# A change to a kernel

A Trainium2 kernel in raw Bass. Each change is traced through the code before it is run; then its result is given, and at the end why.

## The inputs

The reference program's inputs, by name, type and shape:

~~~text
x: float32 [12500, 64]
src: int32 [200000]
dst: int32 [200000]
edge_attr_32: float32 [200000, 32]
edge_type_8: int32 [200000]
edge_weight1: float32 [200000, 1]
L0_gnn_W1n: float32 [64, 128]
L0_gnn_b1n: float32 [128]
L0_gnn_W2n: float32 [128, 64]
L0_gnn_b2n: float32 [64]
L0_gnn_W1e: float32 [32, 64]
L0_gnn_b1e: float32 [64]
L0_gnn_W2e: float32 [64, 64]
L0_gnn_b2e: float32 [64]
L0_gnn_res_w: float32 [1]
L0_gnn_dp_scale: float32 [1]
L0_gnn_gamma: float32 [64]
L0_gnn_beta: float32 [64]
L1_gnn_weight: float32 [4, 64, 64]
L1_gnn_w_comp: float32 [8, 4]
L1_gnn_h_bias: float32 [64]
~~~

## The kernel

This version passes the check below. Parts that the changes do not touch are left out, as marked.

~~~python
import concourse.bass as bass
from concourse import mybir
from contextlib import ExitStack
def kernel_body(
    nc: bass.Bass,
    x: bass.AP,
    src: bass.AP,
    dst: bass.AP,
    edge_attr: bass.AP,
    edge_type: bass.AP,
    edge_weight: bass.AP,
    W1n: bass.AP,
# ... lines 13 to 27 left out
):
    f32 = mybir.dt.float32
    bf16 = mybir.dt.bfloat16
    i32 = mybir.dt.int32
    ALU = mybir.AluOpType
    ACT = mybir.ActivationFunctionType
    AX = mybir.AxisListType
    P = 128
    N, F = x.shape
    E, DE = edge_attr.shape
    R, B = w_comp.shape
    H = W1n.shape[1]
    SLOPE, EPS = 0.1, 1e-5
    assert F == 64 and H == P and DE * 4 == P and B == 4 and 2 * F == P
    NB = -(-N // P)
    LAST_ROWS = N - (NB - 1) * P
    PAIRS = NB // 2
    assert NB == 2 * PAIRS and PAIRS % 2 == 1
    J = 4
    ST = P * J
    FULL = E // ST
    TAIL_P = (E - FULL * ST) // J
    assert TAIL_P * J == E - FULL * ST and 0 < TAIL_P < P
    GROUP = 5
    BODY = 2 * GROUP
    BODIES = FULL // BODY
    assert FULL == BODY * BODIES
    TILES = FULL + 1
    AHEAD = 3
    RC = FULL // P
    R_REST = FULL - RC * P
    node_table = nc.dram_tensor("node_table", (NB * P, F), f32, kind="Internal").ap()
    node_table2 = nc.dram_tensor("node_table2", (NB * P, F), f32, kind="Internal").ap()
    def grouped(a):
        return a[0 : FULL * ST].rearrange("(g s p j) -> g p s j", s=GROUP, p=P, j=J)
    def rest(a):
        return a[FULL * ST : E].rearrange("(p j) -> p j", j=J)
    weight_flat = edge_weight.rearrange("e o -> (e o)")
    attr_groups = edge_attr[0 : FULL * ST, :].rearrange("(g s p j) k -> g p s (j k)", s=GROUP, p=P, j=J)
    attr_rest = edge_attr[FULL * ST : E, :].rearrange("(p j) k -> p (j k)", j=J)
    ctx = ExitStack()
    with ctx:
        def sb(name, shape, dt=f32):
            return ctx.enter_context(nc.sbuf_tensor(name, shape, dt))
        def pb(name, shape, dt=f32):
            return ctx.enter_context(nc.psum_tensor(name, shape, dt))
# ... lines 74 to 81 stand in the diff
        work_i = work[:, :].bitcast(i32)
        at_w = 2 * J * B * F
        is_rel = work[:, at_w : at_w + GROUP * J * R].rearrange("p (e r) -> p e r", r=R)
        at_w += GROUP * J * R
        coef_terms = work[:, at_w : at_w + GROUP * J * B * R].rearrange("p (e b r) -> p e b r", b=B, r=R)
        at_w += GROUP * J * B * R
        onehot_x = work[:, at_w : at_w + J * P].rearrange("p (j n) -> p j n", j=J)
        at_w += J * P
        onehot = work[:, at_w : at_w + 2 * J * P].rearrange("p (r j n) -> p r j n", r=2, j=J)
        dst_rows = work_i[:, 0 : RC * ST].rearrange("p (c e) -> p c e", c=RC)
        dst_rows_r = work_i[0:R_REST, RC * ST : (RC + 1) * ST]
        dst_rows_t = work_i[0:1, (RC + 1) * ST : (RC + 1) * ST + TAIL_P * J]
        at_w = (RC + 2) * ST
        b2e_parts = work[0:1, at_w : at_w + 3 * J * F // 2].bitcast(bf16).rearrange(
            "o (t j f) -> o t j f", t=3, j=J)
        rows = sb("rows", [P, BODY, J, F])
# ... lines 98 to 115 stand in the diff
        b1n_c = sb("b1n_c", [H, 1])
        b1n_low = sb("b1n_low", [H, 1])
        b2n_r = sb("b2n_r", [P, F])
        W1e_d = sb("W1e_d", [P, 2, P])
        W2e_d = sb("W2e_d", [P, P])
        b1e_c = sb("b1e_c", [P, 1])
        b1e_low = sb("b1e_low", [P, 1])
# ... lines 123 to 125 left out
        b2e_3 = sb("b2e_3", [3, J * F], bf16)
        ones_3 = sb("ones_3", [3, P], bf16)
# ... lines 128 to 133 left out
        basis = sb("basis", [P, 2, F])
        wcomp_r = sb("wcomp_r", [P, R, B])
        RCH = RC + 2
# ... lines 137 to 156 stand in the diff
        s_pool = sem("s_pool")
        s_zero = sem("s_zero")
        s_b2e = sem("s_b2e")
        s_b2e3 = sem("s_b2e3")
        s_setup = sem("s_setup")
        s_spans = sem("s_spans")
        s_bcast = sem("s_bcast")
        s_control = sem("s_control")
        s_dve = sem("s_dve")
# ... lines 166 to 181 left out
        gathered = [[sem(f"gathered{l}_{u}") for u in range(BODY)] for l in range(2)]
        transposed = sem("transposed")
        attr_copied = sem("attr_copied")
        mm1_done = sem("mm1_done")
        low_ready = sem("low_ready")
        hid_ready = sem("hid_ready")
# ... lines 188 to 199 stand in the diff
        x_scattered = [sem(f"x_scattered{l}") for l in range(2)]
        x_added = [sem(f"x_added{l}") for l in range(2)]
        centered = sem("centered")
        squared = sem("squared")
        var_ready = sem("var_ready")
        std_ready = sem("std_ready")
# ... lines 206 to 210 left out
        def tile_of(i, u):
            return i * BODY + u
        def slot_of(u):
            return u % BODY
        def half_of(u):
            return (u % BODY) // GROUP
        def uses(i, u):
            return i + (u // BODY) + 1
        def const_loads(sp):
# ... lines 220 to 224 left out
            ld(W1n_d[0:F, 0, :], W1n)
            ld(W1n_d[F:P, 1, :], W1n)
            ld(W2n_s[:], W2n)
            ld(b1n_c[:], b1n.rearrange("(p o) -> p o", o=1))
            ld(b2n_r[:], b2n.rearrange("(o f) -> o f", o=1).to_broadcast([P, F]))
            for pr in range(2):
                for h in range(2):
                    at = (2 * pr + h) * DE
                    ld(W1e_d[at : at + DE, pr, h * F : h * F + F], W1e)
            ld(W2e_d[0:F, 0:F], W2e)
            ld(W2e_d[F:P, F:P], W2e)
            b1e_v = b1e.rearrange("(p o) -> p o", o=1)
            ld(b1e_c[0:F, :], b1e_v)
            ld(b1e_c[F:P, :], b1e_v)
            ld(b2e_f[:], b2e.rearrange("(o f) -> o f", o=1))
            ld(gamma_r[:], gamma.rearrange("(o f) -> o f", o=1).to_broadcast([P, F]))
            ld(beta_r[:], beta.rearrange("(o f) -> o f", o=1).to_broadcast([P, F]))
            ld(hbias_r[:], h_bias.rearrange("(o f) -> o f", o=1).to_broadcast([P, F]))
            ld(res_c[:], res_w.rearrange("(o f) -> o f", o=1).to_broadcast([P, 1]))
            ld(dp_c[:], dp_scale.rearrange("(o f) -> o f", o=1).to_broadcast([P, 1]))
            ld(basis[:], rel_basis.rearrange("(q b) i o -> (b i) q o", q=2))
# ... lines 246 to 251 left out
        NODE_STORES = PAIRS // 2 + 1
        MID_STORES = CHUNKS
        ALL_GATHERS = 16 * J
        @block.sync
        def _(sp):
# ... lines 257 to 262 left out
            sp.dma_start(x_sb[:, cut : NB - 1, :], x_main[:, cut:, :]).then_inc(s_rows, 16)
            sp.dma_start(x_sb[0:LAST_ROWS, NB - 1, :], x[(NB - 1) * P : N, :]).then_inc(s_rows, 16)
# ... lines 265 to 274 left out
            sp.dma_start(b2e_3[:], b2e_parts.rearrange("o t j f -> o t (j f)")).then_inc(s_b2e3, 16)
            def load_group(l, h, g):
# ... lines 277 to 282 left out
                if l == 0:
                    sp.dma_start(attr[:, h, :, :], attr_groups[g]).then_inc(attr_loaded[h], 16)
# ... lines 285 to 291 left out
            def load_tail(l):
                sp.dma_start(src_ix[0:TAIL_P, 0, 0:J], rest(src)).then_inc(src_loaded[l][0], 16)
                sp.dma_start(dst_ix[0:TAIL_P, 0, 0:J], rest(dst)).then_inc(dst_loaded[l][0], 16)
                if l == 0:
                    sp.dma_start(attr[0:TAIL_P, 0, 0, :], attr_rest).then_inc(attr_loaded[0], 16)
                else:
                    sp.dma_start(etype[0:TAIL_P, 0, 0:J], rest(edge_type)).then_inc(type_loaded[0], 16)
                    sp.dma_start(enorm[0:TAIL_P, 0, 0:J], rest(weight_flat)).then_inc(norm_loaded[0], 16)
            def layer_loads(l):
                with sp.Fori(0, BODIES - 1) as i:
                    for h in range(2):
                        sp.wait_ge(msg_ready[l], i * BODY + (h + 1) * GROUP)
                        load_group(l, h, i * 2 + (2 + h))
                sp.wait_ge(msg_ready[l], (BODIES - 1) * BODY + GROUP)
# ... lines 306 to 308 left out
            table_v = node_table[0 : (NB - 2) * P, :].rearrange("(i b p) f -> i p b f", b=4, p=P)
            with sp.Fori(0, PAIRS // 2) as i:
                sp.wait_ge(node_out, i * 2 + 2)
                sp.dma_start(table_v[i], xt_all[:, bass.ds(i * 4, 4), :]).then_inc(table_ready, 16)
            sp.wait_ge(node_out, PAIRS)
            sp.dma_start(
                node_table[(NB - 2) * P :, :].rearrange("(b p) f -> p b f", p=P), xt_all[:, NB - 2 :, :]
            ).then_inc(table_ready, 16)
            layer_loads(0)
            sp.wait_ge(msg_ready[0], TILES)
# ... lines 319 to 327 left out
            for c in range(CHUNKS2):
                sp.wait_ge(normed2, c + 1)
                lo, hi = c * CH2, min((c + 1) * CH2, NB - 1)
# ... lines 331 to 333 left out
            sp.dma_start(out[(NB - 1) * P : N, :], x_sb[0:LAST_ROWS, NB - 1, :]).then_inc(s_out, 16)
            sp.wait_ge(s_out, 16 * (CHUNKS2 + 1))
        @block.gpsimd
        def _(pool):
            nc.gpsimd.memset(W1n_d[:], 0.0).then_inc(s_zero, 1)
            nc.gpsimd.memset(W1e_d[:], 0.0).then_inc(s_zero, 1)
# ... lines 340 to 347 stand in the diff
            ).then_inc(s_pool, 1)
            nc.gpsimd.memset(ones_3[:], 1.0).then_inc(s_pool, 1)
            def stage(q, k):
                pool.wait_ge(s_rows, 16 * 5)
                nc.gpsimd.tensor_copy(
                    x_pair[:, k, :], x_sb[:, bass.ds(q * 2, 2), :].rearrange("p b f -> p (b f)")
# ... lines 354 to 363 left out
            nc.gpsimd.memset(acc0[:], 0.0).then_inc(s_pool, 1)
            nc.gpsimd.memset(acc1[:], 0.0).then_inc(s_pool, 1)
            def gather(l, i, u, slot_used=None):
                table = (node_table, node_table2)[l]
                if slot_used is not None:
                    pool.wait_ge(msg_ready[l], slot_used)
                if (u % GROUP) == 0:
                    pool.wait_ge(src_loaded[l][half_of(u)], uses(i, u) * 16)
                pool.sem_inc(gathers_begun, 1)
                for j in range(J):
                    col = (u % GROUP) * J + j
                    nc.gpsimd.indirect_dma_start(
                        rows[:, slot_of(u), j, :], None, table,
                        bass.IndirectOffsetOnAxis(ap=src_ix[:, half_of(u), col : col + 1], axis=0),
                    ).then_inc(gathered[l][slot_of(u)], 16)
            for l in range(2):
                ready, count = ((table_ready, 16 * NODE_STORES), (table2_ready, 16 * MID_STORES))[l]
                pool.wait_ge(ready, count)
                for u in range(BODY):
                    gather(l, 0, u)
                with pool.Fori(1, BODIES) as i:
                    for u in range(BODY):
                        gather(l, i, u, i * BODY + (u + 1 - BODY))
                gather(l, BODIES, 0, FULL + 1 - BODY)
        @block.scalar
        def _(act):
            act.wait_ge(s_const, 16 * CONST_LOADS)
            nc.scalar.mul(b1n_low[:], b1n_c[:], SLOPE).then_inc(s_setup, 1)
            nc.scalar.mul(b1e_low[:], b1e_c[:], SLOPE).then_inc(s_setup, 1)
            act.wait_ge(s_setup, 2)
            def node_copy(q):
                act.wait_ge(node_T, q + 1)
                nc.scalar.copy(attrT[:], ps_T[:]).then_inc(node_copied, 1)
# ... lines 397 to 403 stand in the diff
                for k in range(2):
                    node_copy(i * 2 + (k + 1))
                    node_lower(i * 2 + k, k)
            node_lower(PAIRS - 1, 0)
            def edge_copy(i, u):
                act.wait_ge(transposed, tile_of(i, u) + 1)
                nc.scalar.copy(attrT[:], ps_T[:]).then_inc(attr_copied, 1)
# ... lines 411 to 426 stand in the diff
            for u in range(BODY + 1):
                step(BODIES - 1, u)
            def square(k, count, cols):
                act.wait_ge(centered, count)
                nc.scalar.activation(work[:, cols], acc0[:, :, :].rearrange("p b f -> p (b f)")[:, cols],
# ... lines 432 to 438 stand in the diff
            for c in range(CHUNKS):
                for norm in range(2):
                    n += 1
                    cols, blocks = chunk(c, CH)
                    square(0, n, cols)
                    root(n, blocks)
            for c in range(CHUNKS2):
                n += 1
                cols, blocks = chunk(c, CH2)
                square(0, n, cols)
                root(n, blocks)
        @block.vector
        def _(dve):
            steps = [0]
            def link(ins):
# ... lines 454 to 461 stand in the diff
            link(nc.vector.tensor_tensor(scale_c[:], res_c[:], dp_c[:], ALU.mult))
            rest_of = b2e_f
            for t in range(3):
                part = b2e_parts[:, t, :, :]
                link(nc.vector.tensor_copy(part, rest_of[:].rearrange("o (j f) -> o j f", j=1).to_broadcast([1, J, F])))
                if t < 2:
                    link(nc.vector.tensor_copy(b2e_up[:], b2e_parts[:, t, 0, :]))
                    link(nc.vector.tensor_tensor(b2e_res[:], rest_of[:], b2e_up[:], ALU.subtract))
                    rest_of = b2e_res
            dve.sem_inc(s_b2e, 1)
            dve.wait_ge(s_rows, 16 * 5)
            for v, op in enumerate((ALU.min, ALU.max)):
# ... lines 474 to 493 stand in the diff
                nc.vector.tensor_tensor(
                    xt_all[:, bass.ds(q * 2, 2), :],
                    ps_o[k][:, 0 : 2 * F].rearrange("p (b f) -> p b f", b=2),
                    b2n_r[:].rearrange("p (o f) -> p o f", o=1).to_broadcast([P, 2, F]),
                    ALU.add,
                ).then_inc(node_out, 1)
            dve.wait_ge(s_b2e3, 16)
            node_hidden(0, 0)
            with dve.Fori(0, PAIRS // 2) as i:
                for k in range(2):
# ... lines 504 to 512 stand in the diff
                s = tile_of(i, u)
                nc.vector.tensor_tensor(
                    rel[:, h, :, :],
                    dst_ix[:, h, :].rearrange("p (s j) -> p s j", j=J),
# ... lines 517 to 610 stand in the diff
                return slice(c * n * F, (c + 1) * n * F), slice(c * n, (c + 1) * n)
            def by_block(ap, n):
                return ap.rearrange("p (b f) -> p b f", f=F)
            def over_features(ap, n):
                return ap.rearrange("p (b o) -> p b o", o=1).to_broadcast([P, n, F])
            def over_blocks(ap, n):
                return ap.rearrange("p (o f) -> p o f", o=1).to_broadcast([P, n, F])
            def center(c, n):
                cols, bl = blocks_of(c, n)
                o = by_block(o_all[:, cols], n)
                link(nc.vector.tensor_reduce(mean[:, bl], o, axis=AX.X, op=ALU.add))
                link(nc.vector.tensor_scalar(mean[:, bl], mean[:, bl], 1.0 / F, None, ALU.mult))
                nc.vector.tensor_tensor(o, o, over_features(mean[:, bl], n), ALU.subtract).then_inc(centered, 1)
            def variance(c, n, count):
                cols, bl = blocks_of(c, n)
                dve.wait_ge(squared, count)
                link(nc.vector.tensor_reduce(var[:, bl], by_block(work[:, cols], n), axis=AX.X, op=ALU.add))
                nc.vector.tensor_scalar(var[:, bl], var[:, bl], 1.0 / F, EPS, ALU.mult, ALU.add).then_inc(
                    var_ready, 1
                )
# ... lines 631 to 644 stand in the diff
                n_norm += 1
                variance(c, CH, n_norm)
                link(by_std(o, c, CH, n_norm, o))
                link(nc.vector.tensor_tensor(o, o, over_blocks(gamma_r[:], CH), ALU.mult))
                link(nc.vector.tensor_tensor(o, o, over_blocks(beta_r[:], CH), ALU.add))
                link(nc.vector.tensor_tensor(o_all[:, cols], o_all[:, cols], x_all[:, cols], ALU.add))
# ... lines 651 to 653 left out
                by_std(o, c, CH, n_norm, by_block(x_all[:, cols], CH)).then_inc(normed, 1)
            def coefficients(i, u, rows_p=P, cols=GROUP * J):
                h = half_of(u)
                dve.wait_ge(type_loaded[h], uses(i, u) * 16)
                link_l(nc.vector.tensor_tensor(
                    is_rel,
                    etype[:, h, :].rearrange("p (e o) -> p e o", o=1).to_broadcast([P, GROUP * J, R]),
                    iota_f[:].rearrange("p (o r) -> p o r", o=1).to_broadcast([P, GROUP * J, R]),
                    ALU.is_equal))
                dve.wait_ge(norm_loaded[h], uses(i, u) * 16)
                link_l(nc.vector.tensor_tensor(
                    is_rel, is_rel,
                    enorm[:, h, :].rearrange("p (e o) -> p e o", o=1).to_broadcast([P, GROUP * J, R]),
                    ALU.mult))
                link_l(nc.vector.tensor_tensor(
                    coef_terms,
# ... lines 670 to 677 stand in the diff
                ins.then_inc(s_link, 1)
# ... lines 679 to 685 stand in the diff
                    scaled[:, ring, :, :, :],
                    rows[:, slot_of(u), :, :].rearrange("p j (o f) -> p j o f", o=1).to_broadcast([P, J, B, F]),
                    coef[:, h, at : at + J, :].rearrange("p j (b o) -> p j b o", o=1).to_broadcast([P, J, B, F]),
                    ALU.mult,
                ).then_inc(msg_ready[1], 1)
            def prepare1(i, u, tail=False):
                if tail:
                    relative_tail(1)
                    coefficients(i, u)
# ... lines 695 to 717 stand in the diff
                o = by_block(o_all[:, cols], CH2)
                dve.wait_ge(transformed, c + 1)
                nc.vector.tensor_tensor(
                    o, by_block(ps_o[c % 2][:, 0 : CH2 * F], CH2), over_blocks(hbias_r[:], CH2), ALU.add
                ).then_inc(bias_added, 1)
                dve.wait_ge(bias_added, c + 1)
                link(nc.vector.scalar_tensor_tensor(
                    o_all[:, cols], o_all[:, cols], 0.0, x_all[:, cols], ALU.max, ALU.add))
                center(c, CH2)
                n_norm += 1
                variance(c, CH2, n_norm)
# ... lines 729 to 735 stand in the diff
                    rows_c = (P, R_REST, 1)[max(0, c - RC + 1)]
                    at = FULL if c == RCH - 1 else c * P
                    last = nc.tensor.matmul(
                        ps_agg[v][:, at : at + rows_c],
                        spans[0:rows_c, c, v : v + 1].to_broadcast([rows_c, P]),
                        ident[0:rows_c, 0:rows_c], start=True, stop=True,
                    )
            last.then_inc(s_bcast, 1)
            def node_transpose(q, k):
                pe.wait_ge(node_staged, q + 1)
                nc.tensor.transpose(ps_T[:], x_pair[:, k, :], ident[:]).then_inc(node_T, 1)
            def node_first(q, k):
# ... lines 748 to 754 stand in the diff
                pe.wait_ge(node_hid, q + 1)
                for b in range(2):
                    last = nc.tensor.matmul(
                        ps_o[k][:, b * F : (b + 1) * F], hid[:, k, b * P : (b + 1) * P], W2n_s[:],
                        start=True, stop=True,
                    )
                last.then_inc(node_mm2, 1)
# ... lines 762 to 777 left out
            further, k_reg, x_done = (pe.alloc_register(f"pe_{n}") for n in ("further", "k", "x_done"))
            def attr_transpose(i, u):
                if u % GROUP == 0:
                    pe.wait_ge(attr_loaded[half_of(u)], uses(i, u) * 16)
                nc.tensor.transpose(ps_T[:], attr[:, half_of(u), u % GROUP, :], ident[:]).then_inc(
                    transposed, 1
                )
            def edge_first(i, u):
# ... lines 786 to 802 stand in the diff
            def sum_by_target(l, hot, bank, ring):
# ... lines 804 to 810 stand in the diff
                    for j in range(J):
                        last = nc.tensor.matmul(
                            bank[:, pr * P : (pr + 1) * P],
                            scaled[:, ring, j, 2 * pr : 2 * pr + 2, :].rearrange("p b f -> p (b f)"),
# ... lines 815 to 841 stand in the diff
            pe.wait_ge(node_out, PAIRS)
# ... lines 843 to 861 stand in the diff
                    pe.wait_ge(bias_added, c - 1)
# ... lines 863 to 869 stand in the diff
_INS = ['x', 'src', 'dst', 'edge_attr_32', 'edge_type_8', 'edge_weight1', 'L0_gnn_W1n', 'L0_gnn_b1n', 'L0_gnn_W2n',
        'L0_gnn_b2n', 'L0_gnn_W1e', 'L0_gnn_b1e', 'L0_gnn_W2e', 'L0_gnn_b2e', 'L0_gnn_res_w', 'L0_gnn_dp_scale',
        'L0_gnn_gamma', 'L0_gnn_beta', 'L1_gnn_weight', 'L1_gnn_w_comp', 'L1_gnn_h_bias']
_OUTS = [((12500, 64), 'float32')]
def kernel(**inputs):
# ... lines 875 to 884 left out
    for i, (shape, dtype) in enumerate(_OUTS):
# ... lines 886 to 891 left out
~~~

## The check

Each version is built for the chip and then run in the instruction-level simulator with its race detector on. The run must end, and the outputs must be finite and agree with the reference within bounds. A version can fail by a data race, a semaphore race, a deadlock, NaN or inf, wrong values, a read of memory that it has not written, or a refusal by the build. The simulator fills memory that was never written with NaN and refuses most reads of bytes that still belong to an earlier tile.

## Change 1, to the kernel above

~~~diff
--- before.py
+++ after.py
@@ -74,8 +74,8 @@
         def sem(name):
             return ctx.enter_context(nc.semaphore(name))
         x_sb = sb("x_sb", [P, NB, F])
-        acc0 = sb("acc0", [P, NB, F])
-        acc1 = sb("acc1", [P, NB, 2, P])
+        acc0 = sb("acc0", [P, NB + 1, F])
+        acc1 = sb("acc1", [P, 2, (NB + 1) * P])
         work = sb("work", [P, NB * F])
         xt_all = work[:, :].rearrange("p (b f) -> p b f", f=F)
         scaled = work[:, 0 : 2 * J * B * F].rearrange("p (r j b f) -> p r j b f", r=2, j=J, b=B)
@@ -98,18 +98,20 @@
         attr = sb("attr", [P, 2, GROUP, J * DE])
         src_ix = sb("src_ix", [P, 2, GROUP * J], i32)
         dst_ix = sb("dst_ix", [P, 2, GROUP * J], i32)
-        etype = sb("etype", [P, 2, GROUP * J], i32)
-        enorm = sb("enorm", [P, 2, GROUP * J])
+        GJ = GROUP * J
+        attr_flat = attr[:, :, :, :].rearrange("p h s k -> p (h s k)")
+        etype = attr_flat[:, 0 : 2 * GJ].bitcast(i32).rearrange("p (h e) -> p h e", h=2)
+        enorm = attr_flat[:, 2 * GJ : 4 * GJ].rearrange("p (h e) -> p h e", h=2)
+        coef = attr_flat[:, 4 * GJ : (4 + 2 * B) * GJ].rearrange("p (h e b) -> p h e b", h=2, b=B)
         rel = sb("rel", [P, 2, GROUP, J])
         rel_x = sb("rel_x", [P, J])
-        x_pair = sb("x_pair", [P, 2, 2 * F])
+        x_pair = rows[:, 0, :, :].rearrange("p (k b) f -> p k (b f)", k=2)
         attrT = sb("attrT", [P, P])
         low = sb("low", [P, 2, 2 * P])
         hid = sb("hid", [P, 2, 2 * P])
-        msg = work[:, 0 : J * F].rearrange("p (j f) -> p j f", j=J)
-        coef = sb("coef", [P, 2, GROUP * J, B])
+        msg = work[:, 0 : 2 * J * F].rearrange("p (r j f) -> p r j f", r=2, j=J)
         ident = sb("ident", [P, P])
-        iota_i = sb("iota_i", [P, P], i32)
+        iota_i = work_i[:, NB * F - P : NB * F]
         iota_f = sb("iota_f", [P, R])
         W1n_d = sb("W1n_d", [P, 2, H])
         W2n_s = sb("W2n_s", [H, F])
@@ -137,20 +139,27 @@
         spans_i = sb("spans_i", [P, RCH, 2], i32)
         spans = sb("spans", [P, RCH, 2])
         base = sb("base", [P, TILES])
-        control = sb("control", [1, TILES, 2], i32)
+        control = sb("control", [1, TILES, 3], i32)
+        turn = work[:, 0:TILES]
+        turn_i = work_i[:, TILES : 2 * TILES]
+        block_i = work_i[0:1, 2 * TILES : 3 * TILES]
+        mask_hi = sb("mask_hi", [P, TILES], bf16)
+        mask_lo = sb("mask_lo", [P, TILES], bf16)
+        part_i = sb("part_i", [P, 1], i32)
+        part_f = sb("part_f", [P, 1])
         CH = 14
         CHUNKS = NB // CH
         CH2 = 7
         CHUNKS2 = NB // CH2
-        mean = sb("mean", [P, NB])
-        var = sb("var", [P, NB])
-        std = sb("std", [P, NB])
-        rstd = sb("rstd", [P, NB])
+        mean = low[:, 0, 0:NB]
+        var = low[:, 1, 0:NB]
         ps_T = pb("ps_T", [P, P])
-        ps_z = [pb(f"ps_z{k}", [P, 512]) for k in range(2)]
+        ps_z = pb("ps_z", [P, 512])
         ps_o = [pb(f"ps_o{k}", [P, 512]) for k in range(2)]
         ps_agg = [pb(f"ps_agg{k}", [P, 512]) for k in range(2)]
+        ps_x = pb("ps_x", [P, 512])
         ps_iota = pb("ps_iota", [P, 512])
+        node_z = [ps_z, ps_x]
         s_const = sem("s_const")
         s_x = sem("s_x")
         s_rows = sem("s_rows")
@@ -188,12 +197,10 @@
         mm2_done = sem("mm2_done")
         msg_ready = [sem("msg_ready"), sem("scaled_ready")]
         rel_ready = [sem(f"rel_ready{l}") for l in range(2)]
-        coef_ready = sem("coef_ready")
         rel_moved = [sem(f"rel_moved{l}") for l in range(2)]
         s_link = sem("s_link")
         gathers_begun = sem("gathers_begun")
         all_added = sem("all_added")
-        onehot_ready = [sem(f"onehot_ready{l}") for l in range(2)]
         scattered = [sem(f"scattered{l}") for l in range(2)]
         added = [sem(f"added{l}") for l in range(2)]
         x_onehot_ready = [sem(f"x_onehot_ready{l}") for l in range(2)]
@@ -340,8 +347,9 @@
             nc.gpsimd.memset(W2e_d[:], 0.0).then_inc(s_zero, 1)
             nc.gpsimd.memset(x_sb[:, NB - 1, :], 0.0).then_inc(s_zero, 1)
             nc.gpsimd.memset(ident[:], 0.0).then_inc(s_pool, 1)
-            nc.gpsimd.iota(iota_i[:], pattern=[[1, P]], base=0, channel_multiplier=0).then_inc(s_pool, 1)
-            pool.wait_ge(s_pool, 2)
+            nc.gpsimd.iota(iota_i, pattern=[[1, P]], base=0, channel_multiplier=0).then_inc(s_pool, 1)
+            nc.gpsimd.iota(part_i[:], pattern=[[0, 1]], base=0, channel_multiplier=1).then_inc(s_pool, 1)
+            pool.wait_ge(s_pool, 3)
             nc.gpsimd.affine_select(
                 out=ident[:], in_=ident[:], compare_op=ALU.not_equal, fill=1.0, base=0,
                 pattern=[[-1, P]], channel_multiplier=1,
@@ -397,7 +405,7 @@
             def node_lower(q, k):
                 act.wait_ge(node_mm1, q + 1)
                 nc.scalar.activation(
-                    low[:, k, :], ps_z[k][:, 0 : 2 * P], ACT.Identity, bias=b1n_low[:], scale=SLOPE
+                    low[:, k, :], node_z[k][:, 0 : 2 * P], ACT.Identity, bias=b1n_low[:], scale=SLOPE
                 ).then_inc(node_low, 1)
             node_copy(0)
             with act.Fori(0, PAIRS // 2) as i:
@@ -411,16 +419,18 @@
             def edge_lower(i, u):
                 act.wait_ge(mm1_done, tile_of(i, u) + 1)
                 nc.scalar.activation(
-                    low[:, 0, :], ps_z[0][:, 0 : 2 * P], ACT.Identity, bias=b1e_low[:], scale=SLOPE
+                    low[:, 0, :], ps_z[:, 0 : 2 * P], ACT.Identity, bias=b1e_low[:], scale=SLOPE
                 ).then_inc(low_ready, 1)
             def step(i, u, last=TILES):
-                if last is None or i * BODY + u + 1 < TILES:
-                    edge_lower(i, u + 1)
                 if last is None or i * BODY + u + 2 < TILES:
-                    edge_copy(i, u + 2)
+                    edge_lower(i, u + 2)
+                if last is None or i * BODY + u + 3 < TILES:
+                    edge_copy(i, u + 3)
             edge_copy(0, 0)
             edge_lower(0, 0)
             edge_copy(0, 1)
+            edge_lower(0, 1)
+            edge_copy(0, 2)
             with act.Fori(0, BODIES - 1) as i:
                 for u in range(BODY):
                     step(i, u, None)
@@ -432,7 +442,7 @@
                                      ACT.Square).then_inc(squared, 1)
             def root(count, blocks):
                 act.wait_ge(var_ready, count)
-                nc.scalar.activation(std[:, blocks], var[:, blocks], ACT.Sqrt).then_inc(std_ready, 1)
+                nc.scalar.activation(var[:, blocks], var[:, blocks], ACT.Sqrt).then_inc(std_ready, 1)
             def chunk(c, n):
                 return slice(c * n * F, (c + 1) * n * F), slice(c * n, (c + 1) * n)
             n = 0
@@ -454,8 +464,10 @@
                 steps[0] += 1
                 ins.then_inc(s_dve, 1)
                 dve.wait_ge(s_dve, steps[0])
-            dve.wait_ge(s_pool, 2)
-            nc.vector.tensor_copy(ps_iota[:, 0:P], iota_i[:])
+            dve.wait_ge(s_pool, 3)
+            for k in range(2):
+                nc.vector.tensor_copy(ps_iota[:, k * P : (k + 1) * P], iota_i)
+            nc.vector.tensor_copy(part_f[:], part_i[:])
             nc.vector.tensor_copy(iota_f[:], iota_i[:, 0:R])
             link(nc.vector.memset(spans_i[:], 0))
             dve.wait_ge(s_const, 16 * CONST_LOADS)
@@ -474,20 +486,26 @@
                 nc.vector.tensor_reduce(spans_i[:, 0:RC, v], dst_rows, axis=AX.X, op=op)
                 nc.vector.tensor_reduce(spans_i[0:R_REST, RC, v : v + 1], dst_rows_r, axis=AX.X, op=op)
                 link(nc.vector.tensor_reduce(spans_i[0:1, RC + 1, v : v + 1], dst_rows_t, axis=AX.X, op=op))
-            link(nc.vector.tensor_scalar(spans_i[:], spans_i[:], 7, None, ALU.logical_shift_right))
             link(nc.vector.tensor_copy(spans[:], spans_i[:]))
-            nc.vector.tensor_tensor(
-                spans[:, :, 1], spans[:, :, 1], spans[:, :, 0], ALU.subtract
-            ).then_inc(s_spans, 1)
+            link(nc.vector.tensor_tensor(spans_i[:, :, 1], spans[:, :, 1], spans[:, :, 0], ALU.subtract))
+            link(nc.vector.tensor_scalar(spans_i[:, :, 1], spans_i[:, :, 1], 7, None, ALU.logical_shift_right))
+            nc.vector.tensor_copy(spans[:, :, 1], spans_i[:, :, 1]).then_inc(s_spans, 1)
             dve.wait_ge(s_bcast, 1)
-            nc.vector.tensor_scalar(base[:], ps_agg[0][:, 0:TILES], float(P), None, ALU.mult)
-            nc.vector.tensor_copy(control[:, :, 0], ps_agg[0][0:1, 0:TILES])
-            nc.vector.tensor_copy(control[:, :, 1], ps_agg[1][0:1, 0:TILES]).then_inc(s_control, 1)
-            dve.wait_ge(s_control, 1)
+            nc.vector.tensor_copy(base[:], ps_agg[0][:, 0:TILES])
+            nc.vector.tensor_copy(control[:, :, 0], ps_agg[1][0:1, 0:TILES])
+            link(nc.vector.tensor_copy(turn_i, ps_agg[0][:, 0:TILES]))
+            link(nc.vector.tensor_scalar(block_i, turn_i[0:1, :], 7, None, ALU.logical_shift_right))
+            link(nc.vector.tensor_scalar(turn_i, turn_i, P - 1, None, ALU.bitwise_and))
+            link(nc.vector.tensor_copy(turn, turn_i))
+            nc.vector.tensor_copy(control[:, :, 2], block_i)
+            link(nc.vector.tensor_scalar(control[:, :, 1], turn[0:1, :], -1.0, float(P), ALU.mult, ALU.add))
+            dve.sem_inc(s_control, 1)
+            nc.vector.tensor_scalar(mask_hi[:], turn, part_f[:], None, ALU.is_le)
+            link(nc.vector.tensor_scalar(mask_lo[:], turn, part_f[:], None, ALU.is_gt))
             def node_hidden(q, k):
                 dve.wait_ge(node_low, q + 1)
                 nc.vector.scalar_tensor_tensor(
-                    hid[:, k, :], ps_z[k][:, 0 : 2 * P], b1n_c[:], low[:, k, :], ALU.add, ALU.max
+                    hid[:, k, :], node_z[k][:, 0 : 2 * P], b1n_c[:], low[:, k, :], ALU.add, ALU.max
                 ).then_inc(node_hid, 1)
             def node_store(q, k):
                 dve.wait_ge(node_mm2, q + 1)
@@ -504,9 +522,18 @@
                     node_hidden(i * 2 + (k + 1), 1 - k)
                     node_store(i * 2 + k, k)
             node_store(PAIRS - 1, 0)
-            first, further, k_reg, x_done = (
-                dve.alloc_register(f"dve_{n}") for n in ("first", "further", "k", "x_done")
+            window, further, rotation, first_block = (
+                [dve.alloc_register(f"dve_{name}{n}") for n in range(2)]
+                for name in ("window", "further", "rotation", "first_block")
             )
+            k_reg, x_done = (dve.alloc_register(f"dve_{n}") for n in ("k", "x_done"))
+            def span_of(l, i, u):
+                ring = u % 2
+                regs, cols = (
+                    ([further[ring], rotation[ring], first_block[ring]], slice(0, 3)),
+                    ([further[ring], window[ring]], slice(0, 2)),
+                )[l]
+                dve.reg_load(regs, control[0:1, bass.ds(tile_of(i, u), 1), cols].rearrange("p o v -> p (o v)"))
             def relative(l, i, u):
                 h = half_of(u)
                 dve.wait_ge(dst_loaded[l][h], uses(i, u) * 16)
@@ -517,94 +544,103 @@
                     base[:, bass.ds(s, GROUP)].rearrange("p (s o) -> p s o", o=1).to_broadcast([P, GROUP, J]),
                     ALU.subtract,
                 ).then_inc(rel_ready[l], 1)
+                dve.wait_ge(rel_ready[l], i * 2 + (u // GROUP) + 1)
             def relative_tail(l):
                 dve.wait_ge(dst_loaded[l][0], (BODIES + 1) * 16)
-                link(nc.vector.memset(rel[:, 0, 0, :], -1.0))
+                nc.vector.memset(rel[:, 0, 0, :], -1.0).then_inc(rel_ready[l], 1)
+                dve.wait_ge(rel_ready[l], BODIES * 2 + 1)
                 nc.vector.tensor_tensor(
                     rel[0:TAIL_P, 0, 0, :],
                     dst_ix[0:TAIL_P, 0, 0:J],
                     base[0:TAIL_P, FULL : FULL + 1].to_broadcast([TAIL_P, J]),
                     ALU.subtract,
                 ).then_inc(rel_ready[l], 1)
-            def one_hot(o, r, done, wait, count):
-                dve.wait_ge(wait, count)
-                nc.vector.tensor_tensor(
+                dve.wait_ge(rel_ready[l], BODIES * 2 + 2)
+            def one_hot(l, o, r, ring):
+                at = bass.ds(dve.snap(rotation[ring]), P) if l == 0 else slice(0, P)
+                return nc.vector.tensor_tensor(
                     o,
-                    ps_iota[:, 0:P].rearrange("p (o n) -> p o n", o=1).to_broadcast([P, J, P]),
+                    ps_iota[:, at].rearrange("p (o n) -> p o n", o=1).to_broadcast([P, J, P]),
                     r.rearrange("p (j o) -> p j o", o=1).to_broadcast([P, J, P]),
                     ALU.is_equal,
-                ).then_inc(done, 1)
-            def main_one_hot(l, i, u, ring):
-                group_no = i * 2 + (u // GROUP) + 1
-                one_hot(onehot[:, ring, :, :], rel[:, half_of(u), u % GROUP, :], onehot_ready[l],
-                        rel_ready[l], group_no)
-            def sums_at(l, blk):
-                if l == 0:
-                    return acc0[:, bass.ds(blk, 1), :].rearrange("p o f -> p (o f)")
-                return acc1[:, bass.ds(blk, 1), :, :].rearrange("p o q n -> p (o q n)")
-            width = (F, 2 * P)
-            def add_sums(l, i, u, bank):
-                s = tile_of(i, u)
-                dve.wait_ge(added[l], s)
-                dve.wait_ge(scattered[l], s + 1)
-                a = sums_at(l, dve.snap(first))
-                nc.vector.tensor_tensor(a, a, bank[:, 0 : width[l]], ALU.add).then_inc(added[l], 1)
-            def extras(l, i, u, bank):
+                )
+            def add_window(l, s, ring, k, bank):
+                if l == 1:
+                    w = dve.snap(window[ring])
+                    a = acc1[:, :, bass.ds(w + k * P, P)]
+                    return nc.vector.tensor_tensor(
+                        a, a, bank[:, 0 : 2 * P].rearrange("p (q n) -> p q n", q=2), ALU.add)
+                first = dve.snap(first_block[ring])
+                for b, mask in enumerate((mask_hi, mask_lo)):
+                    a = acc0[:, bass.ds(first + k + b, 1), :].rearrange("p o f -> p (o f)")
+                    last = nc.vector.scalar_tensor_tensor(
+                        a, bank[:, 0:F], mask[:, bass.ds(s, 1)], a, ALU.mult, ALU.add)
+                return last
+            def add_sums(l, i, u, bank, last=False):
+                if last:
+                    dve.wait_ge(added[l], FULL + 1)
+                dve.wait_ge(scattered[l], tile_of(i, u) + 1)
+                add_window(l, tile_of(i, u), u % 2, 0, bank).then_inc(added[l], 1)
+            def extras(l, i, u):
                 s = tile_of(i, u)
                 dve.reg_mov(k_reg, 0)
-                with dve.While(lambda: dve.snap(k_reg) < dve.snap(further)):
-                    with_prev = rel[:, half_of(u), u % GROUP, :]
-                    dve.wait_ge(added[l], s + 1)
-                    nc.vector.tensor_scalar(with_prev, with_prev, float(P), None, ALU.subtract).then_inc(
-                        rel_moved[l], 1
-                    )
+                with dve.While(lambda: dve.snap(k_reg) < dve.snap(further[u % 2])):
+                    r = rel[:, half_of(u), u % GROUP, :]
+                    dve.wait_ge(added[l], s + 2)
                     dve.reg_add(x_done, x_done, 1)
-                    one_hot(onehot_x, with_prev, x_onehot_ready[l], rel_moved[l], dve.snap(x_done))
+                    nc.vector.tensor_scalar(r, r, float(P), None, ALU.subtract).then_inc(rel_moved[l], 1)
+                    dve.wait_ge(rel_moved[l], dve.snap(x_done))
+                    one_hot(l, onehot_x, r, u % 2).then_inc(x_onehot_ready[l], 1)
                     dve.wait_ge(x_scattered[l], dve.snap(x_done))
-                    a = sums_at(l, dve.snap(first) + dve.snap(k_reg) + 1)
-                    nc.vector.tensor_tensor(a, a, bank[:, 0 : width[l]], ALU.add).then_inc(x_added[l], 1)
+                    add_window(l, s, u % 2, dve.snap(k_reg) + 1, ps_x).then_inc(x_added[l], 1)
                     dve.wait_ge(x_added[l], dve.snap(x_done))
                     dve.reg_add(k_reg, k_reg, 1)
-            def spans_of(i, u):
-                dve.reg_load(
-                    [first, further],
-                    control[0:1, bass.ds(tile_of(i, u), 1), :].rearrange("p o v -> p (o v)"),
-                )
+            def main_one_hot(l, i, u):
+                if u > 0 or not (isinstance(i, int) and i == 0):
+                    dve.wait_ge(added[l], tile_of(i, u))
+                one_hot(l, onehot[:, u % 2, :, :], rel[:, half_of(u), u % GROUP, :], u % 2)
             def edge_hidden(i, u):
                 dve.wait_ge(low_ready, tile_of(i, u) + 1)
                 nc.vector.scalar_tensor_tensor(
-                    hid[:, 0, :], ps_z[0][:, 0 : 2 * P], b1e_c[:], low[:, 0, :], ALU.add, ALU.max
+                    hid[:, 0, :], ps_z[:, 0 : 2 * P], b1e_c[:], low[:, 0, :], ALU.add, ALU.max
                 ).then_inc(hid_ready, 1)
             def message(i, u):
                 dve.wait_ge(gathered[0][slot_of(u)], uses(i, u) * ALL_GATHERS)
                 dve.wait_ge(mm2_done, tile_of(i, u) + 1)
                 nc.vector.tensor_tensor(
-                    msg.rearrange("p j f -> p (j f)"),
-                    ps_o[0][:, 0 : J * F],
+                    msg[:, u % 2, :, :].rearrange("p j f -> p (j f)"),
+                    ps_o[u % 2][:, 0 : J * F],
                     rows[:, slot_of(u), :, :].rearrange("p j f -> p (j f)"),
                     ALU.mult,
                 ).then_inc(msg_ready[0], 1)
-            def step0(i, u, tail=False):
-                spans_of(i, u)
-                if tail and i * BODY + u == FULL:
+            def prepare0(i, u, tail=False):
+                span_of(0, i, u)
+                if tail:
                     relative_tail(0)
                 elif u % GROUP == 0:
                     relative(0, i, u)
-                main_one_hot(0, i, u, 0)
+                main_one_hot(0, i, u)
                 message(i, u)
-                if not (tail and i * BODY + u + 1 >= TILES):
-                    edge_hidden(i, u + 1)
-                add_sums(0, i, u, ps_agg[0])
-                extras(0, i, u, ps_agg[1])
-            dve.wait_ge(s_pool, 6)
+            def step0(i, u, last=None):
+                if last is None or u + 1 <= last:
+                    prepare0(i, u + 1, tail=(last is not None and u + 1 == last))
+                if last is None or u + 2 <= last:
+                    edge_hidden(i, u + 2)
+                add_sums(0, i, u, ps_agg[u % 2], last is not None and u == last)
+                extras(0, i, u)
+            dve.wait_ge(s_pool, 7)
             dve.wait_ge(table_ready, 16 * NODE_STORES)
+            for l in range(2):
+                dve.sem_inc(added[l], 1)
             dve.reg_mov(x_done, 0)
             edge_hidden(0, 0)
+            edge_hidden(0, 1)
+            prepare0(0, 0)
             with dve.Fori(0, BODIES - 1) as i:
                 for u in range(BODY):
                     step0(i, u)
             for u in range(BODY + 1):
-                step0(BODIES - 1, u, tail=True)
+                step0(BODIES - 1, u, last=BODY)
             o_all = acc0[:, :, :].rearrange("p b f -> p (b f)")
             x_all = x_sb[:, :, :].rearrange("p b f -> p (b f)")
             def blocks_of(c, n):
@@ -631,14 +667,14 @@
             def by_std(o, c, n, count, target):
                 cols, bl = blocks_of(c, n)
                 dve.wait_ge(std_ready, count)
-                link(nc.vector.reciprocal(rstd[:, bl], std[:, bl]))
-                return nc.vector.tensor_tensor(target, o, over_features(rstd[:, bl], n), ALU.mult)
+                link(nc.vector.reciprocal(var[:, bl], var[:, bl]))
+                return nc.vector.tensor_tensor(target, o, over_features(var[:, bl], n), ALU.mult)
             n_norm = 0
             for c in range(CHUNKS):
                 cols, bl = blocks_of(c, CH)
                 o = by_block(o_all[:, cols], CH)
                 if c == 0:
-                    dve.wait_ge(added[0], TILES)
+                    dve.wait_ge(added[0], TILES + 1)
                 link(nc.vector.scalar_tensor_tensor(
                     o_all[:, cols], o_all[:, cols], scale_c[:], x_all[:, cols], ALU.mult, ALU.add))
                 center(c, CH)
@@ -670,8 +706,7 @@
                     is_rel.rearrange("p e (o r) -> p e o r", o=1).to_broadcast([P, GROUP * J, B, R]),
                     wcomp_r[:].rearrange("p r b -> p b r").rearrange("p (o b) r -> p o b r", o=1).to_broadcast([P, GROUP * J, B, R]),
                     ALU.mult))
-                nc.vector.tensor_reduce(coef[:, h, :, :], coef_terms, axis=AX.X, op=ALU.add).then_inc(
-                    coef_ready, 1)
+                link_l(nc.vector.tensor_reduce(coef[:, h, :, :], coef_terms, axis=AX.X, op=ALU.add))
             l_steps = dve.alloc_register("dve_link")
             dve.reg_mov(l_steps, 0)
             def link_l(ins):
@@ -679,7 +714,6 @@
                 dve.reg_add(l_steps, l_steps, 1)
                 dve.wait_ge(s_link, dve.snap(l_steps))
             def scale_rows(i, u, ring):
-                dve.wait_ge(coef_ready, i * 2 + (u // GROUP) + 1)
                 dve.wait_ge(gathered[1][slot_of(u)], uses(i, u) * ALL_GATHERS)
                 h, at = half_of(u), (u % GROUP) * J
                 nc.vector.tensor_tensor(
@@ -695,23 +729,25 @@
                 elif u % GROUP == 0:
                     relative(1, i, u)
                     coefficients(i, u)
-                main_one_hot(1, i, u, u % 2)
+                main_one_hot(1, i, u)
                 scale_rows(i, u, u % 2)
-            def finish1(i, u):
-                spans_of(i, u)
-                add_sums(1, i, u, ps_agg[u % 2])
-                extras(1, i, u, ps_z[0])
+            def finish1(i, u, last=False):
+                add_sums(1, i, u, ps_agg[u % 2], last)
+                extras(1, i, u)
+            link(nc.vector.tensor_copy(control[:, :, 1], base[0:1, :]))
             dve.reg_mov(x_done, 0)
             prepare1(0, 0)
             with dve.Fori(0, BODIES - 1) as i:
                 for u in range(BODY):
+                    span_of(1, i, u)
                     prepare1(i, u + 1)
                     finish1(i, u)
             for u in range(BODY + 1):
+                span_of(1, BODIES - 1, u)
                 if u < BODY:
                     prepare1(BODIES - 1, u + 1, tail=(u + 1 == BODY))
-                finish1(BODIES - 1, u)
-            dve.wait_ge(added[1], TILES)
+                finish1(BODIES - 1, u, u == BODY)
+            dve.wait_ge(added[1], TILES + 1)
             nc.vector.memset(spans_i[0:1, 0, :], 0).then_inc(all_added, 1)
             for c in range(CHUNKS2):
                 cols, bl = blocks_of(c, CH2)
@@ -729,7 +765,7 @@
                 by_std(o, c, CH2, n_norm, by_block(x_all[:, cols], CH2)).then_inc(normed2, 1)
         @block.tensor
         def _(pe):
-            pe.wait_ge(s_pool, 4)
+            pe.wait_ge(s_pool, 5)
             pe.wait_ge(s_spans, 1)
             for v in range(2):
                 for c in range(RCH):
@@ -748,7 +784,7 @@
                 pe.wait_ge(node_copied, q + 1)
                 for b in range(2):
                     last = nc.tensor.matmul(
-                        ps_z[k][:, b * P : (b + 1) * P], W1n_d[:, b, :], attrT[:], start=True, stop=True
+                        node_z[k][:, b * P : (b + 1) * P], W1n_d[:, b, :], attrT[:], start=True, stop=True
                     )
                 last.then_inc(node_mm1, 1)
             def node_second(q, k):
@@ -786,17 +822,17 @@
                 pe.wait_ge(attr_copied, tile_of(i, u) + 1)
                 for pr in range(2):
                     last = nc.tensor.matmul(
-                        ps_z[0][:, pr * P : (pr + 1) * P], W1e_d[:, pr, :], attrT[:], start=True, stop=True
+                        ps_z[:, pr * P : (pr + 1) * P], W1e_d[:, pr, :], attrT[:], start=True, stop=True
                     )
                 last.then_inc(mm1_done, 1)
             def edge_second(i, u):
                 pe.wait_ge(hid_ready, tile_of(i, u) + 1)
                 nc.tensor.matmul(
-                    ps_o[0][:, 0 : J * F], ones_3[:], b2e_3[:], start=True, stop=False, skip_group_check=True
+                    ps_o[u % 2][:, 0 : J * F], ones_3[:], b2e_3[:], start=True, stop=False, skip_group_check=True
                 )
                 for pr in range(2):
                     last = nc.tensor.matmul(
-                        ps_o[0][:, pr * P : (pr + 1) * P], hid[:, 0, pr * P : (pr + 1) * P], W2e_d[:],
+                        ps_o[u % 2][:, pr * P : (pr + 1) * P], hid[:, 0, pr * P : (pr + 1) * P], W2e_d[:],
                         start=False, stop=(pr == 1), skip_group_check=True,
                     )
                 last.then_inc(mm2_done, 1)
@@ -804,7 +840,7 @@
                 if l == 0:
                     for j in range(J):
                         last = nc.tensor.matmul(
-                            bank[:, 0:F], hot[:, j, :], msg[:, j, :], start=(j == 0), stop=(j == J - 1)
+                            bank[:, 0:F], hot[:, j, :], msg[:, ring, j, :], start=(j == 0), stop=(j == J - 1)
                         )
                     return last
                 for pr in range(2):
@@ -815,27 +851,25 @@
                             hot[:, j, :], start=(j == 0), stop=(j == J - 1),
                         )
                 return last
-            def scatter(l, i, u, ring, bank, bank_x):
-                s = tile_of(i, u)
-                pe.reg_load(further, control[0:1, bass.ds(s, 1), 1:2].rearrange("p o v -> p (o v)"))
-                pe.wait_ge(onehot_ready[l], s + 1)
+            def scatter(l, i, u):
+                s, ring = tile_of(i, u), u % 2
+                pe.reg_load(further, control[0:1, bass.ds(s, 1), 0:1].rearrange("p o v -> p (o v)"))
                 pe.wait_ge(msg_ready[l], s + 1)
-                sum_by_target(l, onehot[:, ring, :, :], bank, ring).then_inc(scattered[l], 1)
+                sum_by_target(l, onehot[:, ring, :, :], ps_agg[ring], ring).then_inc(scattered[l], 1)
                 pe.reg_mov(k_reg, 0)
                 with pe.While(lambda: pe.snap(k_reg) < pe.snap(further)):
                     pe.reg_add(k_reg, k_reg, 1)
                     pe.reg_add(x_done, x_done, 1)
                     pe.wait_ge(x_onehot_ready[l], pe.snap(x_done))
-                    sum_by_target(l, onehot_x, bank_x, ring).then_inc(x_scattered[l], 1)
-            def step0(i, u, tail=False):
-                scatter(0, i, u, 0, ps_agg[0], ps_agg[1])
-                at = i * BODY + u if tail else 0
-                if at + 1 < TILES:
-                    edge_second(i, u + 1)
-                if at + 2 < TILES:
-                    edge_first(i, u + 2)
-                if at + 3 < TILES:
-                    attr_transpose(i, u + 3)
+                    sum_by_target(l, onehot_x, ps_x, ring).then_inc(x_scattered[l], 1)
+            def step0(i, u, last=None):
+                scatter(0, i, u)
+                if last is None or u + 2 <= last:
+                    edge_second(i, u + 2)
+                if last is None or u + 3 <= last:
+                    edge_first(i, u + 3)
+                if last is None or u + 4 <= last:
+                    attr_transpose(i, u + 4)
             pe.reg_mov(x_done, 0)
             pe.wait_ge(s_control, 1)
             pe.wait_ge(s_b2e3, 16)
@@ -843,19 +877,20 @@
             attr_transpose(0, 0)
             edge_first(0, 0)
             attr_transpose(0, 1)
-            edge_second(0, 0)
-            edge_first(0, 1)
-            attr_transpose(0, 2)
+            for u in range(2):
+                edge_second(0, u)
+                edge_first(0, u + 1)
+                attr_transpose(0, u + 2)
             with pe.Fori(0, BODIES - 1) as i:
                 for u in range(BODY):
                     step0(i, u)
             for u in range(BODY + 1):
-                step0(BODIES - 1, u, tail=True)
+                step0(BODIES - 1, u, last=BODY)
             pe.reg_mov(x_done, 0)
             with pe.Fori(0, BODIES) as i:
                 for u in range(BODY):
-                    scatter(1, i, u, u % 2, ps_agg[u % 2], ps_z[0])
-            scatter(1, BODIES, 0, 0, ps_agg[0], ps_z[0])
+                    scatter(1, i, u)
+            scatter(1, BODIES, 0)
             pe.wait_ge(all_added, 1)
             for c in range(CHUNKS2):
                 if c >= 2:
@@ -863,7 +898,7 @@
                 for b in range(CH2):
                     for pr in range(2):
                         last = nc.tensor.matmul(
-                            ps_o[c % 2][:, b * F : (b + 1) * F], acc1[:, c * CH2 + b, pr, :], basis[:, pr, :],
+                            ps_o[c % 2][:, b * F : (b + 1) * F], acc1[:, pr, (c * CH2 + b) * P : (c * CH2 + b + 1) * P], basis[:, pr, :],
                             start=(pr == 0), stop=(pr == 1),
                         )
                 last.then_inc(transformed, 1)
~~~

### Trace

1. The hunks, in order.
- Buffers: acc0 gains a block; acc1 becomes [P, 2, (NB+1)·P].
- etype, enorm and coef become views of attr. x_pair becomes a view of rows slot 0. msg gets two rings in work. iota_i is the last 128 columns of work.
- control gets three columns. turn, turn_i and block_i are views of work; mask_hi, mask_lo, part_i and part_f are new. mean and var are views of low; std and rstd go.
- PSUM: ps_T, ps_z, ps_o×2, ps_agg×2, ps_x, ps_iota, which is eight banks. onehot_ready and coef_ready go.
- Pool: a part_i iota, counts raised by one. Scalar: pipeline one tile deeper, Sqrt in place.
- Vector: spans set-up, rotation registers, masks, add_window, prepare0/step0, layer 1 order. Tensor: scatter without onehot_ready, second/first/transpose one tile deeper, acc1 indexing.

2. Sizes. N = 12500, so NB = 98, LAST_ROWS = 84, PAIRS = 49. work has 98·64 = 6272 columns. SBUF growth: acc0 +256 B, acc1 +1024 B, control +4·TILES, masks 4·TILES. Against this go etype and enorm 320 B, coef 640 B, x_pair 1024 B, iota_i 512 B and the four stat tiles 1568 B. The net depends on TILES, which E sets. Columns 2·TILES in work and TILES ≤ 512 (the bank slice `ps_agg[0][:, 0:TILES]`) bound the new tiles by 12·512 = 6 KiB at most, against about 2.8 KiB net saved elsewhere. The total over all SBUF tensors cannot be formed, since some of their lines are left out.

3. Does attr hold the views? attr has 2·5·128 = 1280 columns; (4+8)·20 = 240. Yes. In layer 0 attr is read by PE transposes; layer 1's etype loads are queued by sync after `sp.wait_ge(msg_ready[0], TILES)`. message(TILES-1) waits mm2_done of that tile, which follows its transpose, so attr is free by then. The loads of type at lines 319–327 are left out, but load_tail(1) and load_group sit behind that wait or msg_ready[1]. Coef slots: coefficients of half h writes coef[:, h] after vector's own earlier scale_rows, behind the `link_l` waits that coefficients makes first. The tail's etype load writes half 0, waited by type_loaded. Coef read after `link_l`, an s_link wait. The old tail rows of etype hold finite layer-0 attributes or earlier types; partitions TAIL_P.. of slot 0 keep earlier values. Finite.

The etype reload for half 0 follows msg_ready[1] of the group's last tile; the coefficients' read of etype precedes those by a linked chain. Closed.

4. x_pair on rows slot 0: columns J·F = 256 = 2·2F, fits. The `"p (k b) f -> p k (b f)"` grouping holds. Gathers into rows begin after table_ready 16·NODE_STORES; node stores follow node_out, which follows every transpose of x_pair. Ordered through semaphores. src_ix at partitions beyond TAIL_P in the last tile keeps previous indices, and rows there are gathered with them. Closed.

5. iota_i at work columns 6144..6271. Work's other early tenants: dst_rows up to (RC+2)·512 plus b2e_parts 3·4·64/2 = 384 columns. With TILES ≤ 512, RC ≤ 3, so at most 5·512+384 = 2944 columns. No overlap. xt_all later covers the whole of work: block 97 is written by node_store in the vector queue long after `tensor_copy(ps_iota..., iota_i)`, and links follow. The first link's increment is on the memset, which follows those copies on Vector, so its wait covers them too. Is iota_i read after the copies? Printed lines show none.

turn at 0..TILES, turn_i to 2·TILES, block_i to 3·TILES: at most 1536 columns. These overlap dst_rows, which the reduces have read (linked); do they overlap b2e_parts, which sync's DMA to b2e_3 reads? If RC = 2, b2e_parts begins at (RC+2)·512 = 2048 ≥ 3·TILES (TILES ≤ 384 gives 1152). RC = 1: 1536 against ≤ 768. RC = 3: 2560 against 1536. No overlap. Then xt_all overwrites turn: mask_lo's link waits before node_store; mask_hi, `control[:, :, 2]` copy of block_i and other unlinked reads precede a linked vector op. Is the copy of block_i complete before later writes? It precedes the linked op on a FIFO queue. Closed.

6. Span arithmetic. Rows hold min and max of dst per tile. spans_i[:, :, 1] = max − min, then >>7, giving `further`; base = min exactly. Values under 12500, exact in fp32. A PE matmul of fp32 ident against spans: the passing code broadcast min>>7, at most 97; now it broadcasts min itself, up to 12499, which takes 14 bits. Does the PE keep that in fp32? The Trainium skill does not say fp32 matmul truncates; x itself passes through fp32 transposes and fp32 matmuls here, and the product is with 1.0 and 0.0 only. Question left with little weight: the operands are f32, not bitcast. If the transfer were through bf16 it would round; no line casts it.

Tile coverage with k: window k holds dst in [min + 128k, min + 128k + 127]; k from 0 to (max−min)>>7. Right. spans rows unused: spans_i memset 0, diff 0. `link(tensor_tensor(spans_i[:, :, 1], spans...))` writes int from float, exact. The memset of spans_i is linked.

7. Layer 0 rotation. rotation = P − (min & 127), in 1..128. `ps_iota[:, rotation : rotation+P]`, maximum 256 columns: matches the two copies. Column n holds (rotation+n) mod 128. Edge with r = dst − min in 0..127 matches n = (r − rotation) mod 128 = (r + min mod 128) mod 128 = dst mod 128. So partition n of the aggregate is dst mod 128. Block: if n ≥ min mod 128, block first+k; else first+k+1. mask_hi = (turn ≤ p), on b = 0; mask_lo = turn > p on b = 1. `tensor_scalar(mask_hi, turn, part_f, None, is_le)` gives turn ≤ part. Right. Every partition has its own scalar from `mask[:, s]`. With one min = 97·128+x, b = 1 hits block 98, which acc0's NB+1 covers. With k: window k starts at min+128k ≤ max, so first+k ≤ 97, +1 ≤ 98. Good. acc1: w + k·P + P ≤ 12499+128 ≤ 99·128 = 12672. Good.

8. mask is bf16, bank fp32, accumulator fp32: the scalar pointer `mask[:, s]` is bf16. VectorE reads a [P,1] scalar at its own dtype, as the Trainium skill's Vector engine page states. The in0 is in PSUM, in1 in SBUF, one PSUM input. Legal. The one-hot has ps_iota in PSUM and rel in SBUF. node_z tensors in scalar_tensor_tensor likewise one PSUM.

tensor_scalar on an int tensor with logical_shift_right: the old code did likewise over spans_i. `bitwise_and` on turn_i in place, int32. block_i from `turn_i[0:1]`. All integer. Legal by the raw-bit mode described.

9. PSUM bank sharing. ps_iota is read by Vector only. ps_agg[0], [1] for tiles by parity; ps_x for extras; ps_z for edge first. In the node phase node_z = [ps_z, ps_x]. ps_o[u%2] holds the output of edge_second, which message reads.

10. Layer 0 schedule. Prologue PE: transpose 0, first 0, transpose 1; u=0: second 0, first 1, transpose 2; u=1: second 1, first 2, transpose 3. Then step0(u): scatter u, second u+2, first u+3, transpose u+4. Scalar: copy 0, lower 0, copy 1, lower 1, copy 2; step u: lower u+2, copy u+3. Vector: hidden 0, hidden 1, prepare 0; step u: prepare u+1, hidden u+2, add u, extras u.

ps_T: transpose s+1 after first s, which waits attr_copied s+1 (copy of s done, so ps_T read). Ordered. attrT: copy s+1 waits transposed s+2; transpose s+1 is issued after first s on PE, and completes in program order, so first s has read attrT. Good.
ps_z: first s+1 follows second s on PE, which waits hid_ready s+1; hidden s read ps_z, and lower s preceded it. Good. low: lower s+1 waits mm1_done s+2, after hidden s by that chain. hid[:,0]: hidden s+1 waits low_ready s+2, which follows mm1 of s+1, issued after second s on PE; in-order completion makes second s finished. Good.

11. ps_o[s%2]: second s+2 writes after scatter s, which waits msg_ready s+1; message s read ps_o. Good. In the prologue second 0 and 1 write ps_o[0], ps_o[1], which node_store reads; `pe.wait_ge(node_out, PAIRS)` precedes. ps_z first 0 follows that too, and node hidden reads precede node_out. ps_agg: node phase no use.

msg ring: message s+2 is in prepare0(s+2), inside step s+1, after add_sums s waited scattered s+1, and extras of s waited x_scattered. So msg[s%2] is free. onehot[ring]: main_one_hot s+2 waits added ≥ s+2, with the initial sem_inc 1: added = 1 + adds done, so adds 0..s complete, hence scattered s. Good. But rel must be complete: relative waits rel_ready. Good. onehot write to scatter: msg_ready increments on the later message in the vector queue. One-hot and message are both Vector, strict FIFO; msg_ready from a later instruction implies the earlier one's completion? The Vector queue is FIFO with completion in order as the one pipeline drains; the earlier instruction's write tail precedes the later instruction's end. Layer 1 does the same with scale_rows. The page warns that a same-engine read-after-write with no wait reads stale, but here the consumer is PE after a later instruction's completion. Ordered enough.

12. Is rel overwritten early? relative for group h at tile s (u%5==0) writes half h, last used by tiles s−6..; half_of alternates 0,1, so writing half 1 at prepare of tile 5 happens in step 4, before extras 4, which use rel half 0. Good. At tile 10, prepare in step 9 with u+1 = 10: half_of(10) = 0, slot 0; extras 9 uses half 1. Good. relative with u = 10: uses(i,10) = i+2, right; `i*2 + 10//5 + 1` = i*2+3, right. tile_of(i,10) fine. Registers ring u%2: span_of(10) ring 0; step 9 ring 1. Good; BODY even.

dst_ix reload: load_group waits msg_ready; relative waits rel_ready before message. Good. In layer_loads, group 0 of next pass needs msg_ready ≥ (i·10+5); prepare0 runs one ahead; no cycle: prepare of tile 10 in step 9 waits dst loaded after msg 5 tiles. Good. attr_loaded: PE transposes u+4 ≤ tile 13; load of half 0's attr after msg_ready 5, and transposes of tiles 0..4 are done by msg_ready 5 through mm2. PE at step 6 transposes tile 10, waiting attr half 0; msg 5 needs mm2 of 4 only. Good. attr_transpose with u up to 13: half_of(u) 10..13 → 0, uses right.

13. Gather: gathered slots after msg_ready. gather(l,i,u) waits slot_used. message u waits gathered. The vector at prepare of tile 10 waits for slot 0's gather, which waits msg_ready ≥ 1. Good.

Added semaphore in layer 0: add of s does not itself wait for add s−1 before reading the same accumulator. main_one_hot(s+1) in step s waits added ≥ s+1, i.e. adds 0..s−1 complete (1+s). So add s follows completion of add s−1. Within add_window in layer 0, two scalar_tensor_tensor instructions touch different blocks; only the second increments added. Last one: `added ≥ FULL+1` = adds 0..FULL−1. Good. For s=0: skip wait. Then u=1: added ≥ 1, already. Add 1's own predecessor add 0: prepare of 2 waits added ≥ 2. Good. In extras: `added ≥ s+2` = add s complete. Then window k. x_added waited. Good.

The condition `u > 0 or not (i == 0)`: with Fori i not int. Fine. Last BODIES−1 int. Fine.

14. acc0 memset on pool: s_pool counts: ident memset 1, iota 2, part 3, affine 4, ones_3 5, acc0 6, acc1 7. `s_pool ≥ 7` and PE `≥ 5`. All s_pool increments are on compute instructions of one engine, pool, and arrive in order, so Vector's wait on 3 is met by the first three. Good. The wait for 5 after 4,5 on pool: acc0 memset might come before? acc0 follows on FIFO order.

When is the first increment of added[l] by `dve.sem_inc`? The sequencer's; adds follow. The add-one counter has two kinds of increment: sem_inc executes at once, no earlier add. For l = 1 likewise. Nothing waits on added[1] before. Fine.

s_control via sem_inc after links, all complete. The unlinked `control[:, :, 2]` copy and control[:,:,0] copy precede a waited vector op. Vector reg_loads of control happen much later. PE reads column 0 only.

15. PSUM read by Vector of ps_agg during s_bcast: fine. PE writes ps_agg next at scatter 0, after msg_ready. Good. ps_x: node_z[1] last read by node_hidden before node_out; extras later. x_scattered n to add_window n; PE's next extras write waits x_onehot_ready n+1, issued after x_added wait within a tile; across tiles, after the While too. Good. onehot_x rewrite after x_scattered. Good. onehot_x overlap in work: at_w = 2048 + 160 + … layer-1 regions; msg is 0..511 inside scaled. Layer 1's scaled starts after the norm. is_rel 160, coef_terms 640, onehot_x 512, onehot 1024: 2048+160+640+512+1024 = 4384 < 6272. Fine.

16. ps_agg[ring] between tiles: scatter s+2 writes ps_agg[s%2]; it waits msg_ready s+3, emitted in prepare s+2 in step s+1, after main_one_hot s+2 waited added ≥ s+2, adds through s. Good. Both Vector reading ps_agg[0] and PE writing ps_agg[1] are different banks.

17. Norm: mean and var on low[:, 0, 0:98] and low[:, 1, 0:98]; each 98 ≤ 256. low last written by scalar's edge_lower, read by edge_hidden; mean's first write follows on vector after added TILES+1. Scalar's root Sqrt in place after var_ready; reciprocal in place waits std_ready, linked. low rows beyond never read. The mean of acc0 over CH blocks 0..97. work as square target: work[:, cols] versus layer 0 onehot/msg: PE finished by added. Good. `squared`/`centered` waits: variance chunk c uses var[:, bl], both norms reuse var after by_std — the second by_std's tensor_tensor reads var; next variance reduce of the same bl follows center links. First by_std is linked, the normed by_std unlinked but different bl next. Good.

work reuse by square in layer-1 end: square(0,n,cols) writes work while scaled is unused. all_added covers. o_all in layer 1: acc0 reused. Fine.

18. Layer 1: `link(tensor_copy(control[:, :, 1], base[0:1, :]))` writes int of min, then span_of loads [further, window] from slice 0:2. Two registers, two columns. Is reg_load ordered? link waits. Overwriting column 1 while layer 0 reg_loads read it: the sequencer's reads of layer 0 happened earlier in program order. Is PE still reading column 0? Different column bytes.

span_of(1, i, u) before prepare1(u+1): ring u%2. finish1 u uses it. one_hot l=1 uses slice 0:P, rel = dst − min. Windows land at acc1[:, q, w+kP : +P], q and n matching bank[q·128+n], since sum_by_target writes pr·P. The transform reads acc1[:, pr, block·P...]. Consistent.

rel for layer 1: recomputed by relative(1,...), and rel_ready[1] counts. In layer 0 tail, rel_ready reaches BODIES·2+2 by two increments; sequential waits. Good. x_done reset to 0 and semaphores per l, good; rel_moved[l] too.

acc1 zeroed by pool; s_pool 7 waited. scale_rows ring: scaled s+2 written after add s waited scattered. Good. scaled region for ring 0 in work, at first prepare1(0,0): sits over the norm's square output in work; sync's table stores to node_table2 read x_sb (left out). The square output was read by variance. Good.

19. Operand check of `spans[:, :, 1]` copy from strided int, fine. `mask` bitwise widths fine. The dynamic `acc1[:, :, bass.ds(w + k*P, P)]` with k an int 0 or a snapped expression: `dve.snap(k_reg) + 1` times P is an expression multiply; 0·P is int. ps_iota with dynamic column start, a PSUM read at 4-byte multiples, rotation bounded 128+128 ≤ 512. Legal.

20. Register pressure: Vector has 8 + 2 + l_steps registers and snaps; whether the allocator accepts it cannot be read from the printed lines.

21. Forecast. No printed line yields a fault. The riskiest new access is onehot[ring] and ps_agg[ring] reuse without onehot_ready, closed by `dve.wait_ge(added[l], tile_of(i, u))` with the initial `dve.sem_inc(added[l], 1)` and by msg_ready behind it on the FIFO Vector queue. Residual risk: same-queue ordering of the one-hot against msg_ready, and space. The forecast is a pass.

Verdict before the run: it passes the check (chance of passing: 72 in 100).

### Result

The version passed the check.

## Why change 1 passed

A near version failed with a data race:

~~~text
RaceCondition: Single-core race (core 0)
WRITE(work) without proper synchronization with prior op READ(work) which is DVE instruction #27, but this WRITE is only synchronized with DVE instructions through #26.
Prior Instruction I-1266 : DVE TensorScalarPtr wait:S[s_dve]>=15 out=[dt.int32@work_set+782:[[6272, 1], [1, 391]]] in=[dt.int32@work_set+391:[[6272, 1], [1, 391]], 7] op0=AluOpType.logical_shift_right reverse0=False op1=AluOpType.bypass reverse1=False apply_transpose=False is_tensor_scalar_addr=False is_scalar_tensor_tensor=False is_tensor_tensor_scan=False negate_second_output=False 
[cut]
~~~

From that version to this one (the hunks that bear on the fault; 4 others are left out):

~~~diff
--- before.py
+++ after.py
@@ -493,11 +493,12 @@
             dve.wait_ge(s_bcast, 1)
             nc.vector.tensor_copy(base[:], ps_agg[0][:, 0:TILES])
-            nc.vector.tensor_copy(control[:, :, 0], ps_agg[1][0:1, 0:TILES]).then_inc(s_control, 1)
+            nc.vector.tensor_copy(control[:, :, 0], ps_agg[1][0:1, 0:TILES])
             link(nc.vector.tensor_copy(turn_i, ps_agg[0][:, 0:TILES]))
-            nc.vector.tensor_scalar(block_i, turn_i[0:1, :], 7, None, ALU.logical_shift_right)
+            link(nc.vector.tensor_scalar(block_i, turn_i[0:1, :], 7, None, ALU.logical_shift_right))
             link(nc.vector.tensor_scalar(turn_i, turn_i, P - 1, None, ALU.bitwise_and))
             link(nc.vector.tensor_copy(turn, turn_i))
             nc.vector.tensor_copy(control[:, :, 2], block_i)
-            nc.vector.tensor_scalar(control[:, :, 1], turn[0:1, :], -1.0, float(P), ALU.mult, ALU.add)
+            link(nc.vector.tensor_scalar(control[:, :, 1], turn[0:1, :], -1.0, float(P), ALU.mult, ALU.add))
+            dve.sem_inc(s_control, 1)
             nc.vector.tensor_scalar(mask_hi[:], turn, part_f[:], None, ALU.is_le)
             link(nc.vector.tensor_scalar(mask_lo[:], turn, part_f[:], None, ALU.is_gt))
~~~

The set-up of the window positions reuses one buffer in place, and that is where it could most easily have broken. `turn_i` is read by `link(nc.vector.tensor_scalar(block_i, turn_i[0:1, :], 7, None, ALU.logical_shift_right))` and overwritten by the next instruction, `link(nc.vector.tensor_scalar(turn_i, turn_i, P - 1, None, ALU.bitwise_and))`.

In the near version the first of these had no `link`. Its message names that shift: it reads work+391 and writes work+782, 391 columns each, so TILES = 391, `turn_i` begins at 391 and `block_i` at 782. It is DVE instruction #27, and the unnamed write was ordered only through #26. The writer is the `bitwise_and`, the next write to `turn_i`: its own `link` orders every later Vector write past #27.

`link` increments `s_dve` and waits for the new count, so the shift has finished before the overwrite starts. The deciding rule comes from the message: Vector queue order alone does not order a write after an earlier Vector read. The skill page measures same-engine read-after-write as unsafe.

The other edits, the `link` on the write of `control[:, :, 1]`, moving `s_control` to `dve.sem_inc` and the four hunks left out, were not run apart, so the runs do not show whether they were necessary.

The trace in hindsight. The forecast was right, but the deciding pair was never tested. Step 5 follows the copy of `block_i` and closes "on a FIFO queue"; it does not examine the shift's read of `turn_i` against the `bitwise_and`, where the message shows that queue order is not enough. What closes it is `link`.

Step 2's "12·512 = 6 KiB" holds as an upper bound but is looser than its own terms: `control` and the masks grow by 8·TILES, 3128 bytes at 391. Added to 1280 and 8 for the part tiles, against 4064 saved, net growth is 352 bytes.

Step 15's 160 and 640 rest on R = 8, from L1_gnn_w_comp's shape [8, 4]. Step 3 leans on left-out loads. Step 13's accumulator ordering, including the last tile, recounts correctly. The pass settles the register doubt in step 20 and the space doubt, for the build.

To carry over. When a change reuses scratch in place on the Vector engine, check each overwrite against the instruction that last read those bytes, and look for a semaphore wait between them, since this checker does not accept queue order.
